# A change to a kernel

A Trainium2 kernel in raw Bass. Each change is traced through the code before it is run; then its result is given, and at the end why.

## The inputs

From the reference program:

~~~python
kernel_name = 'mk_xattn_seq_d2_seqx_r4_78c51e'
~~~

The reference program's inputs, by name, type and shape:

~~~text
x: float32 [8, 256, 256]
ctx_1024: float32 [8, 77, 256]
mask_Bx1x1xS2_if1: int32 [8, 1, 1, 77]
mask_BxSxS2_ik1: int32 [8, 256, 77]
L0_xattn_wv: float32 [16, 16]
L0_xattn_wk: float32 [16, 16]
L0_xattn_wq: float32 [16, 16]
L0_xattn_w_out: float32 [256, 256]
L0_xattn_b_out: float32 [256]
L0_xattn_g1: float32 [256]
L0_xattn_beta1: float32 [256]
L0_xattn_w_ff1: float32 [256, 1024]
L0_xattn_b_ff1: float32 [1024]
L0_xattn_w_ff2: float32 [1024, 256]
L0_xattn_b_ff2: float32 [256]
L0_xattn_g2: float32 [256]
L0_xattn_beta2: float32 [256]
L1_xattn_W_Q: float32 [256, 256]
L1_xattn_W_K: float32 [256, 256]
L1_xattn_W_V: float32 [256, 256]
L1_xattn_W_O: float32 [256, 256]
L1_xattn_gamma: float32 [256]
L1_xattn_beta: float32 [256]
~~~

## The kernel

This version passes the check below. Parts that the changes do not touch are left out, as marked.

~~~python
from contextlib import ExitStack
import concourse.bass as bass
from concourse import mybir
F32 = mybir.dt.float32
F32R = mybir.dt.float32r
BF16 = mybir.dt.bfloat16
I32 = mybir.dt.int32
ALU = mybir.AluOpType
ACT = mybir.ActivationFunctionType
AX_X = mybir.AxisListType.X
P = 128
B = 8
S = 256
KEYS = 77
E = 256
FF = 1024
HEADS = 16
HD = E // HEADS
QT = S // P
EC = E // P
FC = FF // P
HH = HEADS // EC
UNITS = QT * EC
BANKS = 2
BH = HH // BANKS
K_A = 64
K_B = 16
PAIRS = HH // 2
PW = 2 * HD + 2
TCOLS = HH * (K_A + K_B)
MASKED = -1.0e20
EPS = 1e-5
SCALE = (1.0 / float(E) ** 0.5, 1.0 / float(HD) ** 0.5)
def nth(batch, per, k=0):
    return batch * per + (k + 1)
def build(nc, d, out):
    ctx = ExitStack()
    with ctx:
        def sb(name, shape, dt=F32):
            return ctx.enter_context(nc.sbuf_tensor(name, shape, dt))
        def pb(name, shape, dt=F32):
            return ctx.enter_context(nc.psum_tensor(name, shape, dt))
        def sem(name):
            return ctx.enter_context(nc.semaphore(name))
        def pair(name):
            return [sem(f"{name}_l0"), sem(f"{name}_l1")]
# ... lines 47 to 49 left out
        v_mask = sb("v_mask", [P, 2, 2 * PAIRS, PW])
        cols = sb("cols", [P, 4 * EC + FC])
        rows = sb("rows", [P, 8, E])
        g1c, beta1c, g2c, beta2c = (cols[:, EC * n:EC * n + EC] for n in range(4))
        b_ff1c = cols[:, 4 * EC:]
        shift_cols = sb("shift_cols", [P, FC + EC])
        h_shift, q_shift = shift_cols[:, 0:FC], shift_cols[:, FC:]
        b_out_r, g1_r, beta1_r, b_ff2_r, g2_r, beta2_r, gamma_r, beta_r = (rows[:, n, :] for n in range(8))
        beta1_ff2_r = sb("beta1_ff2_r", [P, E])
# ... lines 59 to 63 left out
        w_out = sb("w_out", [P, EC, E])
        w_vout_s = sb("w_vout_s", [P, 2, EC, E], F32R)
        w1 = sb("w1", [P, EC, FF])
        w2 = sb("w2", [P, FC, E])
        w1_s = sb("w1_s", [P, 2, EC, FF], F32R)
        w2_s = sb("w2_s", [P, 2, FC, E], F32R)
        wq1 = sb("wq1", [P, EC, E])
        wq1_s = sb("wq1_s", [P, 2, EC, E], F32R)
        wk1 = sb("wk1", [P, EC, E])
        wv1 = sb("wv1", [P, EC, E])
        wo1 = sb("wo1", [P, EC, E])
        wo1_s = sb("wo1_s", [P, 2, EC, E], F32R)
        idle = sb("idle", [P, 512], BF16)
        neg_half = sb("neg_half", [P, QT])
        eps = sb("eps", [P, QT])
        x_t = sb("x_t", [P, EC, S])
        x_s = sb("x_s", [P, 2, EC, S], F32R)
        x_n = sb("x_n", [P, QT, E])
        ctx_t = [sb(f"ctx_t{n}", [P, EC, 2 * P]) for n in range(2)]
        ctx_ab = sb("ctx_ab", [P, 2, E])
        m_i = [sb("m_i0", [P, 1, KEYS], I32), sb("m_i1", [P, QT, KEYS], I32)]
        m_bias = [sb("m_bias0", [P, 1, KEYS], BF16), sb("m_bias1", [P, QT, KEYS], BF16)]
        k_s = [sb(f"k_s{n}", [P, 2, EC, KEYS], F32R) for n in range(2)]
        k_bd = [sb(f"k_bd{n}", [P, 2, EC, HH, KEYS], F32R) for n in range(2)]
        v_bd = [sb(f"v_bd{n}", [P, 2, 2 * PAIRS, PW]) for n in range(2)]
# ... lines 89 to 102 left out
        x1_res = sb("x1_res", [P, QT, E])
        h_t = sb("h_t", [P, FC, S])
        h_s = sb("h_s", [P, 2, FC, S], F32R)
        x2_res = sb("x2_res", [P, QT, E])
        q_s = sb("q_s", [P, 2, EC, S], F32R)
        o_n = sb("o_n", [P, QT, E])
        p_s = pb("p_s", [P, 2, 512])
        p_t = pb("p_t", [P, 2, 512])
        p_v = pb("p_v", [P, 512])
        ring = [pb(f"ring{n}", [P, 512]) for n in range(3)]
# ... lines 113 to 117 left out
        ld_wout = sem("ld_wout")
        ld_rows = sem("ld_rows")
        ld_kv1w = sem("ld_kv1w")
        ld_w1 = sem("ld_w1")
        ld_w2 = sem("ld_w2")
        ld_qo1w = sem("ld_qo1w")
        ld_xt = sem("ld_xt")
        ld_xn = sem("ld_xn")
        ld_ctx_t = pair("ld_ctx_t")
        ld_ctx_ab = sem("ld_ctx_ab")
        ld_mask = pair("ld_mask")
        stored = sem("stored")
        ident_b_ready = sem("ident_b_ready")
        pad_ready = sem("pad_ready")
        idle_ready = sem("idle_ready")
        half_ready = sem("half_ready")
        ones_ready = sem("ones_ready")
        g_mm = sem("g_mm")
        g_ready = sem("g_ready")
        wv_bd_ready = sem("wv_bd_ready")
        wvout_mm = sem("wvout_mm")
        wvout_a_ready = sem("wvout_a_ready")
        wvout_b_ready = sem("wvout_b_ready")
        w1_a_ready = sem("w1_a_ready")
        w1_b_ready = sem("w1_b_ready")
        w2_a_ready = sem("w2_a_ready")
        w2_b_ready = sem("w2_b_ready")
# ... lines 145 to 147 left out
        wo1_b_ready = sem("wo1_b_ready")
        shift_mm = sem("shift_mm")
        shift_ready = sem("shift_ready")
        k_bd_first = sem("k_bd_first")
        beta1_ff2_ready = sem("beta1_ff2_ready")
# ... lines 153 to 194 left out
        def iterations(eng, body):
            body(0, 0, None, None)
            body(1, 1, 0, None)
            with eng.Fori(2, B - 1) as i:
                body(i, i, i - 1, i - 2)
            body(B - 1, B - 1, B - 2, B - 3)
            body(B, None, B - 1, B - 2)
            body(B + 1, None, None, B - 1)
        def more(b):
            return b is not None and not (isinstance(b, int) and b + 1 >= B)
        def later(b):
            return not (isinstance(b, int) and b == 0)
        @block.sync
        def _(sp):
            def of_batch(a, b):
                return a[bass.ds(b * P, P)] if not isinstance(b, int) else a[b * P:b * P + P]
            def load_ctx_t(layer, b):
                sp.dma_start(ctx_t[layer][:], of_batch(d["ctx_t"], b)).then_inc(ld_ctx_t[layer], 16)
            def load_mask(layer, b):
                sp.dma_start(m_i[layer][:], of_batch(d["mask0" if layer == 0 else "mask1"], b)).then_inc(ld_mask[layer], 16)
            sp.dma_start(wk_rep[:], d["wk_rep"]).then_inc(ld_fold, 16)
            sp.dma_start(wq_rep[:], d["wq_rep"]).then_inc(ld_fold, 16)
# ... lines 217 to 222 left out
            sp.dma_start(w_out[:], d["w_out"]).then_inc(ld_wout, 16)
            sp.dma_start(cols[:], d["cols"]).then_inc(ld_rows, 16)
            sp.dma_start(w1[:], d["w1"]).then_inc(ld_w1, 16)
            sp.dma_start(rows[:], d["rows"]).then_inc(ld_rows, 16)
            sp.dma_start(x_n[:], of_batch(d["x_n"], 0)).then_inc(ld_xn, 16)
            sp.dma_start(w2[:], d["w2"]).then_inc(ld_w2, 16)
            sp.dma_start(wq1[:], d["wq1"]).then_inc(ld_qo1w, 16)
            sp.dma_start(wo1[:], d["wo1"]).then_inc(ld_qo1w, 16)
            sp.dma_start(wk1[:], d["wk1"]).then_inc(ld_kv1w, 16)
            sp.dma_start(wv1[:], d["wv1"]).then_inc(ld_kv1w, 16)
            def body(i, b, p, t):
                if more(b):
                    sp.wait_ge(x_b_ready, nth(b, 1))
                    sp.dma_start(x_t[:], of_batch(d["x_t"], b + 1)).then_inc(ld_xt, 16)
                    sp.wait_ge(k_mm[0], nth(b, 1))
                    load_ctx_t(0, b + 1)
                    sp.wait_ge(bias_ready[0], nth(b, 1))
                    load_mask(0, b + 1)
                    sp.wait_ge(v_bd_ready[0], nth(b, 1))
                    sp.dma_start(ctx_ab[:], of_batch(d["ctx_ab"], b + 1)).then_inc(ld_ctx_ab, 16)
                if b is not None:
                    if p is not None:
                        sp.wait_ge(k_mm[1], nth(p, 1))
                        sp.wait_ge(v1_mm, nth(p, 2, 1))
                    load_ctx_t(1, b)
                    if p is not None:
                        sp.wait_ge(bias_ready[1], nth(p, 1))
                    load_mask(1, b)
                if t is not None:
                    sp.wait_ge(o_ready, nth(t, 2, 1))
                    sp.dma_start(of_batch(out, t), o_n[:]).then_inc(stored, 16)
                if more(b):
                    sp.wait_ge(y_ready[0], nth(b, 1))
                    sp.dma_start(x_n[:], of_batch(d["x_n"], b + 1)).then_inc(ld_xn, 16)
# ... lines 257 to 259 left out
        def _(pe):
            q_of = [x_s, q_s]
            def products(o, lhs, rhs, start, stop):
                for n, (l, r) in enumerate(((0, 0), (0, 1), (1, 0))):
                    last = pe.matmul(o, lhs(l), rhs(r), start=start and n == 0, stop=stop and n == 2)
                return last
            def scores(layer, b, u, before):
                qt, half = u // EC, u % EC
                if u == 0:
                    if layer == 0:
                        pe.wait_ge(x_b_ready, nth(b, 1))
                    else:
                        pe.wait_ge(q_b_ready, nth(b, 1))
                    pe.wait_ge(bias_ready[layer], nth(b, 1))
                if layer == 0 and not later(b) and u == 0:
                    pe.wait_ge(k_bd_first, 2)
                elif qt == 0:
                    pe.wait_ge(k_bd_ready[layer], nth(b, 2 * EC, 2 * half + 1))
                for n in range(BANKS):
                    if before is not None:
                        pe.wait_ge(diff_ready[before[0]], nth(before[1], UNITS * BANKS, before[2] * BANKS + n))
                    o = p_s[:, n, 0:BH * KEYS]
                    bias = m_bias[layer][:, qt if layer else 0, :].unsqueeze(1).to_broadcast((P, BH, KEYS))
                    pe.matmul(o, ident_b[:], bias, start=True, stop=False)
                    products(o, lambda l: q_of[layer][:, l, half, qt * P:(qt + 1) * P],
                             lambda r: k_bd[layer][:, r, half, n * BH:(n + 1) * BH, :], False, True)\
                        .then_inc(scores_mm[layer], 1)
            def turn(layer, b, u, before):
                pe.wait_ge(prob_ready[layer], nth(b, UNITS, u))
                if before is not None:
                    pe.wait_ge(prob_t_ready[before[0]], nth(before[1], UNITS, before[2]))
                for j in range(PAIRS):
                    pe.transpose(p_t[:, 0, j * P:(j + 1) * P], prob[:, j * P:(j + 1) * P], ident[:])
                pe.transpose(p_t[:, 1, 0:P], prob[:, PAIRS * P:], ident[:]).then_inc(turned_mm[layer], 1)
            def values(layer, b, u, before):
                half = u % EC
                pe.wait_ge(prob_t_ready[layer], nth(b, UNITS, u))
                if u == 0:
                    pe.wait_ge(v_bd_ready[layer], nth(b, 1))
                if half == 0 and before is not None:
                    pe.wait_ge(att_ready[before[0]], nth(before[1], QT, before[2] // EC))
                for j in range(PAIRS):
                    pe.matmul(pv_all[:, half * PAIRS + j, :], prob_t[:, j * P:(j + 1) * P],
                              v_bd[layer][:, 0, half * PAIRS + j, :], start=(half == 0 and j == 0), stop=False,
                              skip_group_check=True)
                pe.matmul(pv_all[:, half * PAIRS:(half + 1) * PAIRS, :], prob_t[:, PAIRS * P:],
                          v_bd[layer][:, 1, half * PAIRS:(half + 1) * PAIRS, :], start=False, stop=True,
                          skip_group_check=True).then_inc(pv_mm[layer], 1)
            def keys(layer, b, bank):
                pe.wait_ge(ld_ctx_t[layer], 16 * b + 16)
                c_t = ctx_t[layer][:, :, K_A:K_A + KEYS]
                for m in range(EC):
                    o = bank[:, m * KEYS:(m + 1) * KEYS]
                    if layer == 0:
                        last = pe.matmul(o, g_bd[:], c_t[:, m, :], start=True, stop=True)
                    else:
                        for c in range(EC):
                            last = pe.matmul(o, wk1[:, c, m * P:(m + 1) * P], c_t[:, c, :],
                                             start=(c == 0), stop=(c == EC - 1))
                last.then_inc(k_mm[layer], 1)
            def values_1(b, part, bank):
                for c in range(EC):
                    last = pe.matmul(bank[:, part * E:(part + 1) * E], ctx_t[1][:, c, part * P:(part + 1) * P], wv1[:, c, :],
                                     start=(c == 0), stop=(c == EC - 1))
                last.then_inc(v1_mm, 1)
            def turn_rows(src, bank):
                for c in range(EC):
                    for qt in range(QT):
                        last = pe.transpose(bank[:, c * S + qt * P:c * S + (qt + 1) * P],
                                            src[:, qt, c * P:(c + 1) * P], ident[:])
                return last
            def to_rows(lhs, w, chunks, bank, qt):
                for c in range(chunks):
                    last = products(bank[:, qt * E:(qt + 1) * E], lambda l: lhs[:, l, c, qt * P:(qt + 1) * P],
                                    lambda r: w[:, r, c, :], c == 0, c == chunks - 1)
                return last
            def to_columns(w, m, rhs, o):
                for c in range(EC):
                    last = products(o, lambda l: w[:, l, c, m * P:(m + 1) * P], lambda r: rhs[:, r, c, :],
                                    c == 0, c == EC - 1)
                return last
            def attention_out(layer, b, bank):
                pe.wait_ge(att_ready[layer], nth(b, QT, QT - 1))
                turn_rows(att[layer], bank).then_inc(att_t_mm[layer], 1)
            def project(layer, b, bank):
                pe.wait_ge(att_b_ready[layer], nth(b, 1))
                for qt in range(QT):
                    last = to_rows(att_s[layer], (w_vout_s, wo1_s)[layer], EC, bank, qt)
                last.then_inc(proj_mm[layer], 1)
            def normed_to_columns(n, b, bank):
                pe.wait_ge(xhat_ready[n], nth(b, QT, QT - 1))
                turn_rows(xhat[n], bank).then_inc(x_t_mm[n], 1)
            def ff1(b, g, bank):
                if g == 0:
                    pe.wait_ge(xn_b_ready[0], nth(b, 1))
                for f in (2 * g, 2 * g + 1):
                    last = to_columns(w1_s, f, xn_s[0], bank[:, (f % 2) * S:(f % 2 + 1) * S])
                last.then_inc(h_mm, 1)
            def query_1(b, bank):
                pe.wait_ge(xn_b_ready[1], nth(b, 1))
                for m in range(EC):
                    last = to_columns(wq1_s, m, xn_s[1], bank[:, m * S:(m + 1) * S])
                last.then_inc(q_mm, 1)
            def keep_awake(n):
                for _ in range(n):
                    pe.matmul(p_s[:, 0, :], idle[:, 0:P], idle[:], start=True, stop=True)
            def fold_shifts(chunks, bank):
                pe.wait_ge(ld_rows, 32)
                for m in chunks:
                    w, beta, at = (w1, beta1c, 0) if m < FC else (wq1, beta2c, FC)
                    if m < FC:
                        pe.wait_ge(ld_w1, 16)
                    else:
                        pe.wait_ge(ld_qo1w, 32)
                    for c in range(EC):
                        last = pe.matmul(bank[:, m:m + 1], w[:, c, (m - at) * P:(m - at + 1) * P], beta[:, c:c + 1],
                                         start=(c == 0), stop=(c == EC - 1))
                last.then_inc(shift_mm, 1)
            pe.wait_ge(idle_ready, 1)
            keep_awake(9)
            pe.wait_ge(ld_fold, 16 * 3)
            pe.matmul(ring[0][:, 0:P], wk_rep[:], wq_rep[:], start=True, stop=True).then_inc(g_mm, 1)
            pe.wait_ge(g_ready, 1)
            keys(0, 0, ring[2])
            keep_awake(8)
            pe.wait_ge(ident_b_ready, 1)
            pe.wait_ge(ld_const, 16)
            def body(i, b, p, t):
                unit = [(0, b, u) if b is not None else None for u in range(UNITS)]
                unit += [(1, p, u) if p is not None else None for u in range(UNITS)]
                older = [(1, t, u) if t is not None else (0, p, u) if p is not None else None for u in (UNITS - 2, UNITS - 1)]
                seq = older + unit
                def s_(s):
                    if unit[s] is not None:
                        scores(*unit[s], seq[s + 1])
                def t_(s):
                    if seq[s + 1] is not None and not (s == 0 and t is None):
                        turn(*seq[s + 1], seq[s])
                def v_(s):
                    if seq[s + 1] is None or (s == 0 and t is None):
                        return
                    tile_before = seq[s] if s else None
                    values(*seq[s + 1], tile_before)
                if p is None and t is None:
                    s_(0)
                    pe.wait_ge(ld_wout, 32)
                    pe.wait_ge(wv_bd_ready, 1)
                    for c in range(EC):
                        last = pe.matmul(ring[1][:, c * E:(c + 1) * E], wv_bd[:], w_out[:, c, :], start=True, stop=True)
                    last.then_inc(wvout_mm, 1)
                    s_(1)
                    t_(1)
                    s_(2)
                    v_(1)
                    t_(2)
                    s_(3)
                    v_(2)
                    t_(3)
                    v_(3)
                else:
                    s_(0)
                    t_(0)
                    if p is not None:
                        pe.wait_ge(k_b_ready[1], nth(p, 1))
                        ff1(p, 2, ring[1])
                        pe.wait_ge(h_ready, nth(p, FC, 1))
                        ff1(p, 3, ring[2])
                    v_(0)
                    s_(1)
                    t_(1)
                    if p is not None:
                        if not later(p):
                            pe.wait_ge(w2_b_ready, 2)
                        pe.wait_ge(h_split, nth(p, FC, FC - 1))
                        to_rows(h_s, w2_s, FC, ring[0], 0).then_inc(ff2_mm, 1)
                    v_(1)
                    s_(2)
                    t_(2)
                    if p is not None:
                        to_rows(h_s, w2_s, FC, ring[1], 1).then_inc(ff2_mm, 1)
                    if t is not None:
                        if b is None and p is None:
                            keep_awake(4)
                        attention_out(1, t, ring[2])
                    v_(2)
                    s_(3)
                    t_(3)
                    if p is not None:
                        if b is None:
                            keep_awake(10)
                        normed_to_columns(1, p, ring[0])
                        pe.wait_ge(ld_ctx_t[1], 16 * p + 16)
                        values_1(p, 0, ring[1])
                    v_(3)
                    if p is not None:
                        if not later(p):
                            pe.wait_ge(wq1_b_ready, 1)
                        query_1(p, ring[0])
                t_(4)
                if p is not None:
                    values_1(p, 1, ring[1])
                if more(b):
                    if t is not None:
                        pe.wait_ge(att_b_ready[1], nth(t, 1))
                    keys(0, b + 1, ring[2])
                v_(4)
                if b is not None and p is None:
                    keep_awake(3)
                s_(4)
                if b is None:
                    if p is not None:
                        project(1, t, ring[0])
                        s_(5)
                        t_(5)
                        s_(6)
                        v_(5)
                        t_(6)
                        s_(7)
                        v_(6)
                        t_(7)
                        v_(7)
                    else:
                        keep_awake(6)
                        project(1, t, ring[0])
                else:
                    if b is not None:
                        if p is not None:
                            pe.wait_ge(v_bd_ready[1], nth(p, 1))
                        else:
                            pe.wait_ge(wvout_b_ready, 1)
                        attention_out(0, b, ring[1])
                    if not later(b):
                        fold_shifts(range(0, 4), ring[0])
                        keep_awake(2)
                    if t is not None:
                        if not later(t):
                            pe.wait_ge(wo1_b_ready, 1)
                        project(1, t, ring[0])
                    s_(5)
                    t_(5)
                    if b is not None:
                        if more(b):
                            pe.wait_ge(k_b_ready[0], nth(b + 1, 1))
                        project(0, b, ring[2])
                    if not later(b):
                        fold_shifts(range(4, FC + EC), ring[0])
                        keep_awake(4)
                    v_(5)
                    t_(6)
                    s_(6)
                    v_(6)
                    s_(7)
                    if b is not None:
                        if p is None:
                            pe.wait_ge(shift_ready, 2)
                        normed_to_columns(0, b, ring[0])
                    t_(7)
                    if b is not None:
                        if not later(b):
                            pe.wait_ge(ld_kv1w, 32)
                        keys(1, b, ring[1])
                    v_(7)
                    if b is not None:
                        if not later(b):
                            pe.wait_ge(w1_b_ready, EC)
                        ff1(b, 0, ring[2])
                        ff1(b, 1, ring[0])
            iterations(pe, body)
        @block.vector
        def _(dve):
            def bias_of(layer, b):
                dve.wait_ge(ld_mask[layer], 16 * b + 16)
                dve.tensor_scalar(m_bias[layer][:], m_i[layer][:], float(layer), MASKED, ALU.is_equal, ALU.mult)\
                   .then_inc(bias_ready[layer], 1)
            def flat(a):
                return a.rearrange("p c q -> p (c q)")
            def low_part(split, src, a_ready, count, done):
                dve.wait_ge(a_ready, count)
                dve.tensor_tensor(flat(split[:, 1]), src, flat(split[:, 0]).bitcast(F32), ALU.subtract).then_inc(done, 1)
            def split(dst, src, done, count):
                dve.tensor_copy(dst[0], src).then_inc(done, 1)
                dve.wait_ge(done, count)
                dve.tensor_tensor(dst[1], src, dst[0].bitcast(F32), ALU.subtract).then_inc(done, 1)
            def low_scaled_weight(split, w, g, c, a_ready, done):
                dve.wait_ge(a_ready, c + 1)
                dve.scalar_tensor_tensor(split[:, 1, c, :], w[:, c, :], g[:, c:c + 1], split[:, 0, c, :].bitcast(F32),
                                         ALU.mult, ALU.subtract).then_inc(done, 1)
            def copy_keys_0(n, ready):
                wide = (P, HH, KEYS)
                dve.wait_ge(ready, 1)
                dve.tensor_tensor(k_bd[0][:, n, 0], k_s[0][:, n, 0, :].bitcast(F32).unsqueeze(1).to_broadcast(wide),
                                  head_mask[:].unsqueeze(2).to_broadcast(wide), ALU.mult).then_inc(k_bd_first, 1)
            dve.memset(idle[:], 0.0).then_inc(idle_ready, 1)
            dve.memset(prob[:, HH * K_A:], 0.0).then_inc(pad_ready, 1)
            dve.wait_ge(ld_fold, 16 * 3)
            by_head = head_mask[:].unsqueeze(2).to_broadcast((P, HH, HD))
            dve.wait_ge(g_mm, 1)
            dve.tensor_tensor(g_bd[:].rearrange("p (h c) -> p h c", h=HH), ring[0][:, 0:P].rearrange("p (h c) -> p h c", h=HH),
                              by_head, ALU.mult).then_inc(g_ready, 1)
            dve.wait_ge(ld_const, 16)
            dve.tensor_copy(ident_b[:], ident[:]).then_inc(ident_b_ready, 1)
            bias_of(0, 0)
            low_part(k_s[0], ring[2][:, 0:EC * KEYS], k_a_ready[0], 1, k_b_ready[0])
            copy_keys_0(0, k_a_ready[0])
            copy_keys_0(1, k_b_ready[0])
# ... lines 565 to 571 left out
            def shifted(layer, b, u, before):
                four = p_s[:, :, 0:BH * KEYS].rearrange("p n (h k) -> p n h k", h=BH)
                for n in range(BANKS):
                    dve.wait_ge(scores_mm[layer], nth(b, UNITS * BANKS, u * BANKS + n))
                    dve.tensor_reduce(neg_max[:, n * BH:(n + 1) * BH], four[:, n], AX_X, ALU.max, negate=True)\
                       .then_inc(max_ready[layer], 1)
                if before is not None:
# ... lines 579 to 584 left out
            def normalise(layer, b, qt):
                dve.wait_ge(pv_mm[layer], nth(b, UNITS, qt * EC + EC - 1))
                dve.reciprocal(rden[:], pv_all[:, :, 2 * HD:]).then_inc(rden_ready[layer], 1)
                dve.wait_ge(rden_ready[layer], nth(b, QT, qt))
                dve.tensor_tensor(att[layer][:, qt, :].rearrange("p (j h c) -> p j h c", h=2, c=HD),
                                  pv_all[:, :, 0:2 * HD].rearrange("p j (h c) -> p j h c", h=2),
                                  rden[:].unsqueeze(3).to_broadcast((P, 2 * PAIRS, 2, HD)), ALU.mult)\
                   .then_inc(att_ready[layer], 1)
            def residual_sum(n, b, bank, res):
                dve.tensor_tensor(ysum[n][:].rearrange("p q e -> p (q e)"), bank[:], res[:].rearrange("p q e -> p (q e)"),
                                  ALU.add).then_inc(y_ready[n], 1)
            def statistics(n, b):
                dve.wait_ge(y_ready[n], nth(b, 1))
                for qt in range(QT):
                    dve.bn_stats(stats[n][:, qt, :], ysum[n][:, qt, :]).then_inc(stats_ready[n], 1)
                dve.drain()
                for qt in range(QT):
                    dve.bn_aggr(mean_var[n][:, qt, :], stats[n][:, qt, :]).then_inc(mv_ready[n], 1)
            def sum_and_stats_1(b, qt):
                dve.wait_ge(ff2_mm, nth(b, QT, qt))
                dve.tensor_tensor(ysum[1][:, qt, :], ring[qt][:, qt * E:(qt + 1) * E], x1_res[:, qt, :], ALU.add)\
                   .then_inc(y_ready[1], 1)
                dve.wait_ge(y_ready[1], nth(b, QT, qt))
                dve.bn_stats(stats[1][:, qt, :], ysum[1][:, qt, :]).then_inc(stats_ready[1], 1)
                dve.drain()
                dve.bn_aggr(mean_var[1][:, qt, :], stats[1][:, qt, :]).then_inc(mv_ready[1], 1)
            def normed(n, b):
                dve.wait_ge(rstd_ready[n], nth(b, 2, 1))
                for qt in range(QT):
                    dve.tensor_scalar(xhat[n][:, qt, :], ysum[n][:, qt, :], mean_var[n][:, qt, 0:1],
                                      rstd[n][:, qt:qt + 1], ALU.subtract, ALU.mult).then_inc(xhat_ready[n], 1)
            def split_hidden(b, g):
                dve.wait_ge(h_ready, nth(b, FC, 2 * g + 1))
                split([flat(h_s[:, n, 2 * g:2 * g + 2]) for n in range(2)], flat(h_t[:, 2 * g:2 * g + 2]),
                      h_split, nth(b, FC, 2 * g))
            def low_query(b, bank):
                dve.wait_ge(q_a_ready, nth(b, 1))
                for m in range(EC):
                    last = dve.scalar_tensor_tensor(q_s[:, 1, m, :], bank[:, m * S:(m + 1) * S], q_shift[:, m:m + 1],
                                                    q_s[:, 0, m, :].bitcast(F32), ALU.add, ALU.subtract)
                last.then_inc(q_b_ready, 1)
            def body(i, b, p, t):
                unit = [(0, b, u) if b is not None else None for u in range(UNITS)]
                unit += [(1, p, u) if p is not None else None for u in range(UNITS)]
                seq = [(1, t, UNITS - 1) if t is not None else (0, p, UNITS - 1) if p is not None else None] + unit
                def d_(s):
                    if unit[s] is not None:
                        shifted(*unit[s], seq[s])
# ... lines 633 to 640 left out
                d_(1)
                if not later(b):
                    low_part(w_vout_s, ring[1][:], wvout_a_ready, 1, wvout_b_ready)
                if t is not None:
                    normalise(1, t, 1)
                if p is not None:
                    if later(p):
                        dve.wait_ge(scores_mm[1], nth(p - 1, UNITS * BANKS, UNITS * BANKS - 1))
                    bias_of(1, p)
                if p is not None:
                    dve.wait_ge(x1_res_ready, nth(p, 2, 1))
                    sum_and_stats_1(p, 0)
                d_(2)
                if p is not None:
                    sum_and_stats_1(p, 1)
                if t is not None:
                    low_part(att_s[1], ring[2][:], att_a_ready[1], nth(t, 1), att_b_ready[1])
                if p is not None:
                    if later(p):
                        dve.wait_ge(x2_res_ready, nth(p - 1, 2, 1))
                    normed(1, p)
                if p is not None and b is not None:
                    normalise(0, b, 0)
                d_(3)
                if p is None and b is not None:
                    normalise(0, b, 0)
                    for c in range(EC):
                        low_scaled_weight(w1_s, w1, g1c, c, w1_a_ready, w1_b_ready)
                if p is not None:
                    low_part(xn_s[1], ring[0][:], xn_a_ready[1], nth(p, 1), xn_b_ready[1])
                if p is not None:
                    low_query(p, ring[0])
                    dve.wait_ge(v1_mm, nth(p, 2, 1))
                    dve.tensor_tensor(v_bd[1][:, :, :, 0:2 * HD], ring[1][:].rearrange("p (a j c) -> p a j c", a=2, c=2 * HD),
# ... lines 675 to 683 left out
                    low_part(att_s[0], ring[1][:], att_a_ready[0], nth(b, 1), att_b_ready[0])
                d_(5)
                if b is not None:
                    dve.wait_ge(proj_mm[0], nth(b, 1))
                    dve.wait_ge(xres_ready, nth(b, 1))
                    residual_sum(0, b, ring[2], x_n)
                    statistics(0, b)
                if t is not None:
                    dve.wait_ge(proj_mm[1], nth(t, 1))
                    dve.wait_ge(x2_res_ready, nth(t, 2, 1))
                    residual_sum(2, t, ring[0], x2_res)
                if not later(b):
                    dve.wait_ge(shift_mm, 2)
                    dve.tensor_tensor(h_shift, ring[0][:, 0:FC], b_ff1c, ALU.add).then_inc(shift_ready, 1)
                    dve.tensor_copy(q_shift, ring[0][:, FC:FC + EC]).then_inc(shift_ready, 1)
                d_(6)
                if b is not None:
                    normed(0, b)
                if not later(b):
                    for c in range(EC):
                        low_scaled_weight(wq1_s, wq1, g2c, c, wq1_a_ready, wq1_b_ready)
                if p is not None and b is not None:
                    normalise(1, p, 0)
                if t is not None:
                    statistics(2, t)
                if b is not None:
                    low_part(xn_s[0], ring[0][:], xn_a_ready[0], nth(b, 1), xn_b_ready[0])
                d_(7)
                if p is not None and b is None:
                    normalise(1, p, 0)
                if t is not None:
                    if later(t):
                        dve.wait_ge(o_ready, nth(t - 1, 2, 1))
                    normed(2, t)
# ... lines 718 to 721 left out
        def _(act):
            def exponential(layer, b, u, before):
                act.wait_ge(diff_ready[layer], nth(b, UNITS * BANKS, u * BANKS + 1))
                if before is not None:
                    act.wait_ge(turned_mm[before[0]], nth(before[1], UNITS, before[2]))
                act.activation(prob[:, 0:HH * K_A].rearrange("p (h k) -> p h k", h=HH), diff[:, :, 0:K_A], ACT.Exp,
                               scale=SCALE[layer])
                act.activation(prob[:, HH * K_A:].rearrange("p (h k) -> p h k", h=HH)[:, :, 0:KEYS - K_A],
                               diff[:, :, K_A:], ACT.Exp, scale=SCALE[layer]).then_inc(prob_ready[layer], 1)
            def copy_turned(layer, b, u, before):
                act.wait_ge(turned_mm[layer], nth(b, UNITS, u))
                if before is not None:
                    act.wait_ge(pv_mm[before[0]], nth(before[1], UNITS, before[2]))
                act.activation(prob_t[:], pt_flat, ACT.Copy).then_inc(prob_t_ready[layer], 1)
            def high_part(split, src, produced, count, done):
                act.wait_ge(produced, count)
                act.activation(split[:, 0].rearrange("p c q -> p (c q)"), src, ACT.Copy).then_inc(done, 1)
            def high_query(b, bank):
                act.wait_ge(q_mm, nth(b, 1))
                for m in range(EC):
                    last = act.activation(q_s[:, 0, m, :], bank[:, m * S:(m + 1) * S], ACT.Identity, bias=q_shift[:, m:m + 1])
                last.then_inc(q_a_ready, 1)
            def high_scaled_weight(split, w, g, c, done):
                act.activation(split[:, 0, c, :], w[:, c, :], ACT.Copy, scale=g[:, c:c + 1]).then_inc(done, 1)
            def hidden(b, g, bank):
                act.wait_ge(h_mm, nth(b, FC // 2, g))
                for f in (2 * g, 2 * g + 1):
                    act.activation(h_t[:, f, :], bank[:, (f % 2) * S:(f % 2 + 1) * S], ACT.Relu,
                                   bias=h_shift[:, f:f + 1]).then_inc(h_ready, 1)
            act.dma_start(x_t[:], d["x_t"][0:P]).then_inc(ld_xt, 16)
            act.dma_start(ident[:], d["ident"]).then_inc(ld_const, 16)
            high_part(x_s, x_t[:].rearrange("p c q -> p (c q)"), ld_xt, 16, x_a_ready)
            high_part(k_s[0], ring[2][:, 0:EC * KEYS], k_mm[0], 1, k_a_ready[0])
            act.wait_ge(pad_ready, 1)
            def body(i, b, p, t):
                unit = [(0, b, u) if b is not None else None for u in range(UNITS)]
                unit += [(1, p, u) if p is not None else None for u in range(UNITS)]
                older = [(1, t, u) if t is not None else (0, p, u) if p is not None else None for u in (UNITS - 2, UNITS - 1)]
                seq = older + unit
                def c_(s):
                    if seq[s + 1] is not None and not (s == 0 and t is None):
                        copy_turned(*seq[s + 1], seq[s])
                def e_(s):
                    if unit[s] is not None:
                        exponential(*unit[s], seq[s + 1])
                if p is not None:
                    if not later(p):
                        act.wait_ge(shift_ready, 2)
                    hidden(p, 0, ring[2])
                    hidden(p, 1, ring[0])
                c_(0)
                e_(0)
                if not later(b):
                    high_part(w_vout_s, ring[1][:], wvout_mm, 1, wvout_a_ready)
                if p is not None:
                    hidden(p, 2, ring[1])
                    hidden(p, 3, ring[2])
                c_(1)
                e_(1)
                if not later(b):
                    act.wait_ge(ld_rows, 32)
                    act.wait_ge(ld_w1, 16)
                    high_scaled_weight(w1_s, w1, g1c, 0, w1_a_ready)
                c_(2)
                if t is not None:
                    high_part(att_s[1], ring[2][:], att_t_mm[1], nth(t, 1), att_a_ready[1])
                e_(2)
                if not later(b):
                    high_scaled_weight(w1_s, w1, g1c, 1, w1_a_ready)
                c_(3)
                if p is not None:
                    high_part(xn_s[1], ring[0][:], x_t_mm[1], nth(p, 1), xn_a_ready[1])
                e_(3)
                if not later(b):
                    act.wait_ge(ld_w2, 16)
                    act.activation(w2_s[:, 0, 0:FC // 2], w2[:, 0:FC // 2], ACT.Copy).then_inc(w2_a_ready, 1)
                if p is not None:
                    high_query(p, ring[0])
                c_(4)
                if more(b):
                    high_part(k_s[0], ring[2][:, 0:EC * KEYS], k_mm[0], nth(b + 1, 1), k_a_ready[0])
                    act.wait_ge(scores_mm[0], nth(b, UNITS * BANKS, UNITS * BANKS - 1))
                    high_part(x_s, x_t[:].rearrange("p c q -> p (c q)"), ld_xt, 16 * b + 32, x_a_ready)
                if not later(b):
                    act.activation(w2_s[:, 0, FC // 2:], w2[:, FC // 2:], ACT.Copy).then_inc(w2_a_ready, 1)
                if b is not None:
                    high_part(att_s[0], ring[1][:], att_t_mm[0], nth(b, 1), att_a_ready[0])
# ... lines 809 to 812 left out
                e_(6)
                if not later(b):
                    act.wait_ge(ld_qo1w, 32)
                    for c in range(EC):
                        high_scaled_weight(wq1_s, wq1, g2c, c, wq1_a_ready)
                    act.activation(wo1_s[:, 0], wo1[:], ACT.Copy).then_inc(wo1_a_ready, 1)
                if b is not None:
                    high_part(xn_s[0], ring[0][:], x_t_mm[0], nth(b, 1), xn_a_ready[0])
# ... lines 821 to 823 left out
                e_(7)
            iterations(act, body)
        @block.gpsimd
        def _(pool):
            def low_x(b):
                pool.wait_ge(x_a_ready, nth(b, 1))
                pool.tensor_tensor(x_s[:, 1], x_t[:], x_s[:, 0].bitcast(F32), ALU.subtract).then_inc(x_b_ready, 1)
            def block_keys(layer, b):
                wide = (P, HH, KEYS)
                first = layer == 0 and not later(b)
                for c in range(first, EC):
                    for n in range(2):
                        if c == first:
                            pool.wait_ge((k_a_ready, k_b_ready)[n][layer], nth(b, 1))
                        pool.tensor_tensor(k_bd[layer][:, n, c], k_s[layer][:, n, c, :].bitcast(F32).unsqueeze(1).to_broadcast(wide),
                                           head_mask[:].unsqueeze(2).to_broadcast(wide), ALU.mult)\
                            .then_inc(k_bd_ready[layer], 1 + first)
            def block_values_0(b):
                pool.wait_ge(ld_ctx_ab, 16 * b + 16)
                pool.tensor_tensor(v_bd[0][:, :, :, 0:2 * HD], ctx_ab[:].rearrange("p a (j c) -> p a j c", c=2 * HD),
                                   v_mask[:, :, :, 0:2 * HD], ALU.mult).then_inc(v_bd_ready[0], 1)
            def inverse_deviation(n, b):
                pool.wait_ge(mv_ready[n], nth(b, QT, QT - 1))
                pool.tensor_tensor(var_eps[n][:], mean_var[n][:, :, 1], eps[:], ALU.add).then_inc(rstd_ready[n], 1)
                pool.wait_ge(rstd_ready[n], nth(b, 2, 0))
                pool.tensor_tensor(rstd[n][:], var_eps[n][:], neg_half[:], ALU.pow).then_inc(rstd_ready[n], 1)
            def gain_and_shift(n, b, dst, g, shift, done):
                pool.wait_ge(xhat_ready[n], nth(b, QT, QT - 1))
                wide = (P, QT, E)
                pool.tensor_tensor(dst[:], xhat[n][:], g.unsqueeze(1).to_broadcast(wide), ALU.mult).then_inc(done, 1)
                pool.wait_ge(done, nth(b, 2, 0))
                pool.tensor_tensor(dst[:], dst[:], shift.unsqueeze(1).to_broadcast(wide), ALU.add).then_inc(done, 1)
# ... lines 856 to 863 left out
            block_values_0(0)
            pool.wait_ge(ld_rows, 32)
            pool.tensor_tensor(beta1_ff2_r[:], beta1_r, b_ff2_r, ALU.add).then_inc(beta1_ff2_ready, 1)
            pool.wait_ge(beta1_ff2_ready, 1)
            def body(i, b, p, t):
                if p is not None:
                    if later(p):
                        pool.wait_ge(scores_mm[1], nth(p - 1, UNITS * BANKS, UNITS * BANKS - 1))
                    block_keys(1, p)
                if b is not None:
                    pool.wait_ge(ld_xn, 16 * b + 16)
                    pool.tensor_tensor(x_n[:], x_n[:], b_out_r.unsqueeze(1).to_broadcast((P, QT, E)), ALU.add)\
                        .then_inc(xres_ready, 1)
                if not later(b):
                    for n in range(2):
                        chunks = slice(n * FC // 2, (n + 1) * FC // 2)
                        pool.wait_ge(w2_a_ready, n + 1)
                        pool.tensor_tensor(w2_s[:, 1, chunks], w2[:, chunks], w2_s[:, 0, chunks].bitcast(F32), ALU.subtract)\
                            .then_inc(w2_b_ready, 1)
                if p is not None:
                    inverse_deviation(1, p)
                if more(b):
                    pool.wait_ge(scores_mm[0], nth(b, UNITS * BANKS, UNITS * BANKS - 1))
                    low_x(b + 1)
                    block_keys(0, b + 1)
                if b is not None:
                    inverse_deviation(0, b)
                if more(b):
                    pool.wait_ge(pv_mm[0], nth(b, UNITS, UNITS - 1))
                    block_values_0(b + 1)
                if t is not None:
                    inverse_deviation(2, t)
                if p is not None:
                    if later(p):
                        pool.wait_ge(y_ready[2], nth(p - 1, 1))
                    gain_and_shift(1, p, x2_res, g2_r, beta2_r, x2_res_ready)
                if b is not None:
                    if p is not None:
                        pool.wait_ge(y_ready[1], nth(p, QT, QT - 1))
                    gain_and_shift(0, b, x1_res, g1_r, beta1_ff2_r[:], x1_res_ready)
                if not later(b):
                    pool.wait_ge(wo1_a_ready, 1)
                    pool.tensor_tensor(wo1_s[:, 1], wo1[:], wo1_s[:, 0].bitcast(F32), ALU.subtract).then_inc(wo1_b_ready, 1)
                if t is not None:
                    if later(t):
                        pool.wait_ge(stored, 16 * t)
                    gain_and_shift(2, t, o_n, gamma_r, beta_r, o_ready)
            iterations(pool, body)
def kernel(**inputs):
# ... lines 913 to 917 left out
    x, c = a["x"], a["ctx_1024"]
    def chunks(w):
        return w.reshape(-1, P, w.shape[1]).transpose(1, 0, 2)
    def by_batch(w):
        return w.reshape(B, -1, P, w.shape[2]).transpose(0, 2, 1, 3).reshape(B * P, -1, w.shape[2])
    c_ab = np.zeros((B, P, 2, E), c.dtype)
    c_ab[:, :, 0] = np.tile(c[:, :K_A], (1, 2, 1))
    tail = np.zeros((B, K_B, E), c.dtype)
    tail[:, :KEYS - K_A] = c[:, K_A:]
    c_ab[:, :, 1] = np.tile(tail, (1, HH, 1))
# ... lines 928 to 937 left out
    arrays = {
# ... lines 939 to 949 left out
        "wk_rep": np.tile(a["L0_xattn_wk"].T, (1, HH)),
        "wq_rep": np.tile(a["L0_xattn_wq"].T, (1, HH)),
        "wv_rep": np.tile(a["L0_xattn_wv"].T, (HH, HH)),
# ... lines 953 to 962 left out
    d = {k[3:]: nc.dram_tensor(k, v.shape, mb.dt.from_np(v.dtype), kind="ExternalInput").ap() for k, v in arrays.items()}
    out = nc.dram_tensor("out", (B * P, QT, E), F32, kind="ExternalOutput").ap()
# ... lines 965 to 969 left out
~~~

## The check

Each version is built for the chip and then run in the instruction-level simulator with its race detector on. The run must end, and the outputs must be finite and agree with the reference within bounds. A version can fail by a data race, a semaphore race, a deadlock, NaN or inf, wrong values, a read of memory that it has not written, or a refusal by the build. The simulator fills memory that was never written with NaN and refuses most reads of bytes that still belong to an earlier tile. The race detector takes semaphore waits and drains, with what follows from them, as order. Queue order serves between TensorE's matmuls and transposes, except in the row-tile case below; on another engine it does not order a compute instruction's write after an earlier compute instruction's read, whatever the distance. It also counts as data races, when nothing orders them, two engines on one PSUM bank and 32-partition quadrant, reads included; two matmuls from different row tiles of one tiling mode into one bank and quadrant; and two Pool instructions in which different Q7 cores both read or both write the same 16 partitions, the cores being counted from each operand's start partition. A wait on an engine's compute instruction covers its earlier compute instructions. Most reads of SBUF or PSUM bytes last written under another tensor's name are refused, padding included.

## Change 1, to the kernel above

~~~diff
--- before.py
+++ after.py
@@ -73,7 +73,6 @@
         wv1 = sb("wv1", [P, EC, E])
         wo1 = sb("wo1", [P, EC, E])
         wo1_s = sb("wo1_s", [P, 2, EC, E], F32R)
-        idle = sb("idle", [P, 512], BF16)
         neg_half = sb("neg_half", [P, QT])
         eps = sb("eps", [P, QT])
         x_t = sb("x_t", [P, EC, S])
@@ -129,7 +128,6 @@
         stored = sem("stored")
         ident_b_ready = sem("ident_b_ready")
         pad_ready = sem("pad_ready")
-        idle_ready = sem("idle_ready")
         half_ready = sem("half_ready")
         ones_ready = sem("ones_ready")
         g_mm = sem("g_mm")
@@ -360,28 +358,16 @@
                 for m in range(EC):
                     last = to_columns(wq1_s, m, xn_s[1], bank[:, m * S:(m + 1) * S])
                 last.then_inc(q_mm, 1)
-            def keep_awake(n):
-                for _ in range(n):
-                    pe.matmul(p_s[:, 0, :], idle[:, 0:P], idle[:], start=True, stop=True)
-            def fold_shifts(chunks, bank):
-                pe.wait_ge(ld_rows, 32)
+            def fold_shift(w, beta, chunks, bank):
                 for m in chunks:
-                    w, beta, at = (w1, beta1c, 0) if m < FC else (wq1, beta2c, FC)
-                    if m < FC:
-                        pe.wait_ge(ld_w1, 16)
-                    else:
-                        pe.wait_ge(ld_qo1w, 32)
                     for c in range(EC):
-                        last = pe.matmul(bank[:, m:m + 1], w[:, c, (m - at) * P:(m - at + 1) * P], beta[:, c:c + 1],
+                        last = pe.matmul(bank[:, m:m + 1], w[:, c, m * P:(m + 1) * P], beta[:, c:c + 1],
                                          start=(c == 0), stop=(c == EC - 1))
                 last.then_inc(shift_mm, 1)
-            pe.wait_ge(idle_ready, 1)
-            keep_awake(9)
             pe.wait_ge(ld_fold, 16 * 3)
             pe.matmul(ring[0][:, 0:P], wk_rep[:], wq_rep[:], start=True, stop=True).then_inc(g_mm, 1)
             pe.wait_ge(g_ready, 1)
             keys(0, 0, ring[2])
-            keep_awake(8)
             pe.wait_ge(ident_b_ready, 1)
             pe.wait_ge(ld_const, 16)
             def body(i, b, p, t):
@@ -409,12 +395,16 @@
                     last.then_inc(wvout_mm, 1)
                     s_(1)
                     t_(1)
+                    pe.wait_ge(ld_rows, 32)
+                    pe.wait_ge(ld_w1, 16)
+                    fold_shift(w1, beta1c, range(0, 1), ring[0])
                     s_(2)
                     v_(1)
                     t_(2)
                     s_(3)
                     v_(2)
                     t_(3)
+                    fold_shift(w1, beta1c, range(1, 3), ring[0])
                     v_(3)
                 else:
                     s_(0)
@@ -438,15 +428,14 @@
                     if p is not None:
                         to_rows(h_s, w2_s, FC, ring[1], 1).then_inc(ff2_mm, 1)
                     if t is not None:
-                        if b is None and p is None:
-                            keep_awake(4)
                         attention_out(1, t, ring[2])
+                    elif p is not None:
+                        pe.wait_ge(ld_qo1w, 32)
+                        fold_shift(wq1, beta2c, range(EC), ring[2])
                     v_(2)
                     s_(3)
                     t_(3)
                     if p is not None:
-                        if b is None:
-                            keep_awake(10)
                         normed_to_columns(1, p, ring[0])
                         pe.wait_ge(ld_ctx_t[1], 16 * p + 16)
                         values_1(p, 0, ring[1])
@@ -461,10 +450,10 @@
                 if more(b):
                     if t is not None:
                         pe.wait_ge(att_b_ready[1], nth(t, 1))
+                    elif p is not None:
+                        pe.wait_ge(shift_ready, 2)
                     keys(0, b + 1, ring[2])
                 v_(4)
-                if b is not None and p is None:
-                    keep_awake(3)
                 s_(4)
                 if b is None:
                     if p is not None:
@@ -479,7 +468,6 @@
                         t_(7)
                         v_(7)
                     else:
-                        keep_awake(6)
                         project(1, t, ring[0])
                 else:
                     if b is not None:
@@ -489,8 +477,7 @@
                             pe.wait_ge(wvout_b_ready, 1)
                         attention_out(0, b, ring[1])
                     if not later(b):
-                        fold_shifts(range(0, 4), ring[0])
-                        keep_awake(2)
+                        fold_shift(w1, beta1c, range(3, 5), ring[0])
                     if t is not None:
                         if not later(t):
                             pe.wait_ge(wo1_b_ready, 1)
@@ -502,8 +489,7 @@
                             pe.wait_ge(k_b_ready[0], nth(b + 1, 1))
                         project(0, b, ring[2])
                     if not later(b):
-                        fold_shifts(range(4, FC + EC), ring[0])
-                        keep_awake(4)
+                        fold_shift(w1, beta1c, range(5, FC), ring[0])
                     v_(5)
                     t_(6)
                     s_(6)
@@ -511,7 +497,7 @@
                     s_(7)
                     if b is not None:
                         if p is None:
-                            pe.wait_ge(shift_ready, 2)
+                            pe.wait_ge(shift_ready, 1)
                         normed_to_columns(0, b, ring[0])
                     t_(7)
                     if b is not None:
@@ -549,7 +535,6 @@
                 dve.wait_ge(ready, 1)
                 dve.tensor_tensor(k_bd[0][:, n, 0], k_s[0][:, n, 0, :].bitcast(F32).unsqueeze(1).to_broadcast(wide),
                                   head_mask[:].unsqueeze(2).to_broadcast(wide), ALU.mult).then_inc(k_bd_first, 1)
-            dve.memset(idle[:], 0.0).then_inc(idle_ready, 1)
             dve.memset(prob[:, HH * K_A:], 0.0).then_inc(pad_ready, 1)
             dve.wait_ge(ld_fold, 16 * 3)
             by_head = head_mask[:].unsqueeze(2).to_broadcast((P, HH, HD))
@@ -659,6 +644,9 @@
                     if later(p):
                         dve.wait_ge(x2_res_ready, nth(p - 1, 2, 1))
                     normed(1, p)
+                    if t is None:
+                        dve.wait_ge(shift_mm, 5)
+                        dve.tensor_copy(q_shift, ring[2][:, 0:EC]).then_inc(shift_ready, 1)
                 if p is not None and b is not None:
                     normalise(0, b, 0)
                 d_(3)
@@ -693,9 +681,8 @@
                     dve.wait_ge(x2_res_ready, nth(t, 2, 1))
                     residual_sum(2, t, ring[0], x2_res)
                 if not later(b):
-                    dve.wait_ge(shift_mm, 2)
+                    dve.wait_ge(shift_mm, 4)
                     dve.tensor_tensor(h_shift, ring[0][:, 0:FC], b_ff1c, ALU.add).then_inc(shift_ready, 1)
-                    dve.tensor_copy(q_shift, ring[0][:, FC:FC + EC]).then_inc(shift_ready, 1)
                 d_(6)
                 if b is not None:
                     normed(0, b)
@@ -738,6 +725,8 @@
                 act.activation(split[:, 0].rearrange("p c q -> p (c q)"), src, ACT.Copy).then_inc(done, 1)
             def high_query(b, bank):
                 act.wait_ge(q_mm, nth(b, 1))
+                if not later(b):
+                    act.wait_ge(shift_ready, 2)
                 for m in range(EC):
                     last = act.activation(q_s[:, 0, m, :], bank[:, m * S:(m + 1) * S], ACT.Identity, bias=q_shift[:, m:m + 1])
                 last.then_inc(q_a_ready, 1)
@@ -766,7 +755,7 @@
                         exponential(*unit[s], seq[s + 1])
                 if p is not None:
                     if not later(p):
-                        act.wait_ge(shift_ready, 2)
+                        act.wait_ge(shift_ready, 1)
                     hidden(p, 0, ring[2])
                     hidden(p, 1, ring[0])
                 c_(0)
~~~

### Trace

1. Hunks in order.
- `idle` (SBUF, 512 bf16) and the semaphore `idle_ready` go.
- `keep_awake`, which wrote `p_s[:, 0, :]`, goes, with its start-up wait and all its calls.
- `fold_shifts` becomes `fold_shift(w, beta, chunks, bank)`, with no waits inside and column `m` of `bank`.
- First batch on PE: waits on `ld_rows` and `ld_w1`, then w1 columns 0, then 1-2, into `ring[0]`. Later in that body come 3-4 and 5-7.
- Second body: `ld_qo1w` wait and the wq1 fold into `ring[2]`, columns 0-1.
- PE gains `shift_ready` >= 2 before `keys(0, b + 1, ring[2])`, and its wait before `normed_to_columns(0, ...)` falls from 2 to 1.
- DVE: the idle memset goes; the `q_shift` copy moves to after `normed(1, p)` with `shift_mm` >= 5; the `h_shift` wait becomes 4.
- ACT: `high_query` gains `shift_ready` >= 2 for batch 0; the wait before `hidden` becomes 1.

2. Removed `idle`. Do any printed lines still name it? The users were the memset, `keep_awake` and its calls, all deleted. Some body lines are left out and cannot be checked. `p_s` itself is read only through `p_s[:, :, 0:BH * KEYS]`, that is 4*77 = 308 columns per bank, and `scores` writes exactly those, beginning with `start=True`. No read relied on the zeros. The `idle_ready` wait ordered only the idle memset; the `prob` pad reaches PE through `pad_ready` on ACT and then `prob_ready`.

3. Fold columns and count. FC = 8, EC = 2. In the first body the calls are `range(0, 1)`, `range(1, 3)`, `range(3, 5)`, `range(5, FC)`: columns 0, 1-2, 3-4, 5-7, all eight once. Each call increments once, on its last matmul, so `shift_mm` reaches 4, which is what `dve.wait_ge(shift_mm, 4)` asks. The wq1 call makes 5, asked by `dve.wait_ge(shift_mm, 5)`. The slice `w[:, c, m * P:(m + 1) * P]` gives the old w1 and wq1 chunks.

4. Does splitting the folds damage finished columns? Each later `start=True` clears written bits over the bank. The Trainium skill's PSUM page states that only bits are cleared, not data, and each column's two-matmul group ends before the next begins. Finished columns keep their values, and nothing accumulates onto them.

5. Is `ring[0]` free that early? Its earlier use is `ring[0][:, 0:P]`, read by DVE for `g_bd`, and PE passed `pe.wait_ge(g_ready, 1)`. Between the first fold and the last in body 0, PE writes `ring[1]` (wvout, attention), `ring[2]` (keys, project), `p_s`, `p_t` and `p_v`. `project(1, t, ring[0])` is skipped as t is None. DVE reads the bank only after `shift_mm` 4, and PE rewrites it at `normed_to_columns(0, ...)` after `shift_ready` >= 1, the increment on that read. No bank conflict arises.

6. Operands. `beta1c` lies in `cols`; `pe.wait_ge(ld_rows, 32)` needs both DMAs on that semaphore (`cols` and `rows`), so it is complete. `ld_w1` has one DMA, 16. For wq1, `ld_qo1w` has wq1 and wo1, 32 together. The wq1 fold comes one body later than the `ld_rows` wait on the same queue.

7. Which bodies run the wq1 fold? `elif p is not None` sits under `if t is not None` in the else branch: (1, 1, 0, None) only. In the loop t is an expression, and in the last three bodies it is a number. DVE's `if t is None` inside `if p is not None` selects the same body, and so does PE's new `elif` before `keys`, with `more(1)` true for B = 8. The sides match.

8. Is `ring[2]` free at the wq1 fold? The preceding writer is `ff1(0, 3, ring[2])`, read by ACT in `hidden(0, 3, ring[2])`. Before the first `to_rows` PE waits `h_split` >= nth(0, 8, 7) = 8. `split_hidden(0, 3)` first waits `h_ready` >= 8, the increment of the final Relu out of `ring[2]`. Two increments per split make 8 only after all four groups, so ACT has finished reading. The calls of `split_hidden` are in lines left out, but the printed wait supports the order. `ring[0]` and `ring[1]` hold the `to_rows` halves, so DVE's sums read other banks.

9. Next write to `ring[2]` after the fold: `keys(0, 2, ring[2])`, behind `pe.wait_ge(shift_ready, 2)`, the increment of the `q_shift` copy. ACT's `high_part(att_s[1], ring[2])` is skipped in this body, and its `k_s[0]` read follows `k_mm[0]`. Ordered.

10. Could the waits form a cycle in body 1? DVE stops at `shift_mm` 5 after `sum_and_stats_1(0, 1)` and `normed(1, 0)`. PE needs, before the fold, only `s_(2)` (`diff_ready` of unit 1, from `d_(1)`), `t_(2)` (ACT's exponential of unit 1) and `to_rows`. None lies behind DVE's new wait; `d_(3)` is needed later. `normed` depends on Pool's `inverse_deviation(1, 0)`, fed by `mv_ready[1]` already issued. PE's wait for 2 depends on that copy, which nothing after `keys` feeds. In body 0 the fourth fold follows `project(0, 0, ring[2])`, and DVE waits for it only after `proj_mm[0]`. No cycle.

11. Readers of `q_shift`. ACT: `high_query(0)` waits 2 before using it as bias; later batches follow on ACT after that wait. DVE's `low_query` reads a column it wrote itself, where queue order would not suffice: the Vector page warns that a same-engine read after write can be stale. It waits `q_a_ready` >= 1, which ACT raises only after `shift_ready` 2, closing the path. `h_shift` is another column range of `shift_cols`, so ACT's Relu reads do not meet the copy's write.

12. Lowered waits. `hidden` needs only `h_shift`, the first increment; the second depends on `shift_mm` 5, which PE raises long after passing `shift_ready` 1, so value 1 cannot come from the wrong increment. Likewise the fifth `shift_mm` follows DVE's wait for 4, through `shift_ready` 1.

13. Lost cover from the old wq1 wait: does `query_1` see both halves of `wq1_s` with `wq1_b_ready` >= 1, when two increments exist? It also waits `xn_b_ready[1]`, an increment issued by DVE a body later, and that covers both earlier low parts; each low part waited on ACT's high part. The count is harmless.

14. Weighing. The riskiest new access is the wq1 fold into `ring[2]` with its DVE read; `h_split` >= 8 closes its front and `shift_ready` >= 2 before `keys` closes its back. Values stay the same, as does every reader's order. The forecast is a pass, with the residue in lines left out.

Verdict before the run: it passes the check (chance of passing: 92 in 100).

### Result

The version passed the check.

## Why change 1 passed

A near version failed with a data race:

~~~text
PsumBankConflict: PSUM bank conflict (core 0): PE WRITE(p_s) and the earlier DVE READ(p_s) both use PSUM bank 0, partitions 0-31, and nothing orders them: the earlier instruction is DVE instruction #25 and engine PE is only synchronized with DVE instructions through #24.
Prior Instruction I-1907 : DVE TensorReduce wait:S[scores_mm_l0]>=7 out=[dt.float32@neg_max_set:[[8, 128], [1, 4]]] in=[dt.float32@p_s_set:[[1024, 128], [77, 4], [1, 77]]] op=AluOpType.max axis=AxisListType.X negate=True  update:S[max_ready_l0]++1
[cut]
~~~

From that version to this one (the hunks that bear on the fault; 14 others are left out):

~~~diff
--- before.py
+++ after.py
@@ -361,24 +359,14 @@
                     last = to_columns(wq1_s, m, xn_s[1], bank[:, m * S:(m + 1) * S])
                 last.then_inc(q_mm, 1)
-            def keep_awake(n):
-                for _ in range(n):
-                    pe.matmul(p_s[:, 0, :], idle[:, 0:P], idle[:], start=True, stop=True)
-            def fold_shifts(bank):
-                pe.wait_ge(ld_rows, 32)
-                pe.wait_ge(ld_w1, 16)
-                pe.wait_ge(ld_qo1w, 32)
-                for w, beta, chunks, at in ((w1, beta1c, FC, 0), (wq1, beta2c, EC, FC)):
-                    for m in range(chunks):
-                        for c in range(EC):
-                            last = pe.matmul(bank[:, at + m:at + m + 1], w[:, c, m * P:(m + 1) * P], beta[:, c:c + 1],
-                                             start=(c == 0), stop=(c == EC - 1))
+            def fold_shift(w, beta, chunks, bank):
+                for m in chunks:
+                    for c in range(EC):
+                        last = pe.matmul(bank[:, m:m + 1], w[:, c, m * P:(m + 1) * P], beta[:, c:c + 1],
+                                         start=(c == 0), stop=(c == EC - 1))
                 last.then_inc(shift_mm, 1)
-            pe.wait_ge(idle_ready, 1)
-            keep_awake(9)
             pe.wait_ge(ld_fold, 16 * 3)
             pe.matmul(ring[0][:, 0:P], wk_rep[:], wq_rep[:], start=True, stop=True).then_inc(g_mm, 1)
             pe.wait_ge(g_ready, 1)
             keys(0, 0, ring[2])
-            keep_awake(8)
             pe.wait_ge(ident_b_ready, 1)
             pe.wait_ge(ld_const, 16)
@@ -414,5 +405,5 @@
                     v_(2)
                     t_(3)
-                    keep_awake(4)
+                    fold_shift(w1, beta1c, range(1, 3), ring[0])
                     v_(3)
                 else:
~~~

The easiest place to break is the slot after `t_(3)` in the first body. The near version had `keep_awake(4)` there, and its matmuls write `p_s[:, 0, :]`.

The message blames a DVE reduce with `wait:S[scores_mm_l0]>=7`. That is `nth(0, 8, 6)`: batch 0, unit 3, bank 0. Before that slot, `s_(3)` had issued unit 3's scores, but `t_(3)` turns `seq[4]`, which is unit 2, and waits for unit 2's `prob_ready` and unit 1's `prob_t_ready`, not for unit 3. Nothing put PE behind unit 3's reduce, which agrees with "through #24".

Now `fold_shift(w1, beta1c, range(1, 3), ring[0])` stands in that slot and does not touch `p_s`. `ring[0]` is free through `pe.wait_ge(g_ready, 1)`, and DVE reads the fold only after `shift_mm` 4. The next writer of `p_s` is body 1's `scores`, which waits on `diff_ready` of unit 3 first.

The passing kernel's `keep_awake(3)` was protected by `t_(4)`, which waits for unit 3's `prob_ready`.

The deciding rule is two engines on one PSUM bank and quadrant with no order between them. The message reports it, and the PSUM skill page states it as a hardware error.

The trace in hindsight. The forecast was right. Step 5 decided it: `ring[0]` is free from `g_ready` until the DVE read. One entry in its list is false: the wvout matmuls into `ring[1]` come before the first fold, not between the first and the last; the conclusion stands. Steps 8 and 9 closed `ring[2]` with `h_split` 8 and `shift_ready` 2.

Step 10 is false in "needs, before the fold, only `s_(2)`", `t_(2)` and `to_rows`. PE also passes `k_b_ready[1]`, `h_ready`, `w2_b_ready`, `h_split`, `s_(0)`, `s_(1)`, `t_(1)` and `v_(1)` first. None of these lies behind DVE's new wait, so the absence of a cycle stands.

Step 2 checked that no zeros were needed, but did not look at the order of `p_s` accesses.

Step 8 partly rests on left-out `split_hidden` calls. The run settles the doubts about `ring[2]`, the counts and the cycle in the simulator; a chip run is not run.

To carry over. When a filler or folded matmul is placed between pipelined steps, find which unit the preceding wait covers. Check that it includes the last reader of the PSUM bank being written, not the unit before it.
